# A change to a kernel

A Trainium2 kernel in raw Bass. Each change is traced through the code before it is run; then its result is given, and at the end why.

## The inputs

From the reference program:

~~~python
kernel_name = 'mk_seq_postln_d1_jaxref_r4_920df3'
_drawn_inputs = setup_inputs
def setup_inputs(seed: int=0):
    np.random.seed(seed)
    _w = jnp.asarray
    def _L0_attn_setup():
        import jax, jax.numpy as jnp
        import numpy as np
        B, T, C, H = (2, 512, 256, 16)
        HS = C // H
        def _rope_cos_sin(t, hs):
            pos = jnp.arange(t, dtype=jnp.float32)[:, None]
            i = jnp.arange(1, hs // 2 + 1, dtype=jnp.float32)[None]
            theta = 1.0 / 10000.0 ** (2.0 * (i - 1.0) / hs)
            ang = pos * theta
            return (jnp.cos(ang), jnp.sin(ang))
        def _apply_rope(u, cos, sin):
            u2 = u.reshape(*u.shape[:-1], HS // 2, 2)
            x0, x1 = (u2[..., 0], u2[..., 1])
            c = cos[None, None]
            s = sin[None, None]
            r0 = x0 * c - x1 * s
            r1 = x0 * s + x1 * c
            return jnp.stack([r0, r1], axis=-1).reshape(u.shape)
        key = jax.random.key(seed)
        ks = jax.random.split(key, 5)
        return {'x': jax.random.normal(ks[0], (B, T, C), dtype=jnp.float32), 'W_qkv': jax.random.normal(ks[1], (C, 3 * C), dtype=jnp.float32) * 0.02, 'b_qkv': jax.random.normal(ks[2], (3 * C,), dtype=jnp.float32) * 0.02, 'W_proj': jax.random.normal(ks[3], (C, C), dtype=jnp.float32) * 0.02, 'b_proj': jax.random.normal(ks[4], (C,), dtype=jnp.float32) * 0.02}
    _L0_attn_in = _L0_attn_setup()
    def _L0_ffn_setup():
        import jax, jax.numpy as jnp
        import numpy as np
        B, S, D = (4, 512, 256)
        E = 8
        DFF = 1024
        CAP_FACTOR = 1.25
        key = jax.random.key(seed)
        ks = jax.random.split(key, 4)
        std_gate = float(np.sqrt(0.1 / D))
        inputs = jax.random.normal(ks[0], (B, S, D), dtype=jnp.float32)
        gate_w = jax.random.normal(ks[1], (E, D), dtype=jnp.float32) * std_gate
        w1 = jax.random.normal(ks[2], (E, D, DFF), dtype=jnp.float32) * (1.0 / np.sqrt(D))
        b1 = jnp.zeros((E, DFF), dtype=jnp.float32)
        w2 = jax.random.normal(ks[3], (E, DFF, D), dtype=jnp.float32) * (1.0 / np.sqrt(DFF))
        b2 = jnp.zeros((E, D), dtype=jnp.float32)
        return {'inputs': inputs, 'gate_w': gate_w, 'w1': w1, 'b1': b1, 'w2': w2, 'b2': b2}
    _L0_ffn_in = _L0_ffn_setup()
    _d = {'L0_attn_x': _L0_attn_in['x'], 'L0_attn_W_qkv': _L0_attn_in['W_qkv'], 'L0_attn_b_qkv': _L0_attn_in['b_qkv'], 'L0_attn_W_proj': _L0_attn_in['W_proj'], 'L0_attn_b_proj': _L0_attn_in['b_proj'], 'L0_ffn_gate_w': _L0_ffn_in['gate_w'], 'L0_ffn_w1': _L0_ffn_in['w1'], 'L0_ffn_b1': _L0_ffn_in['b1'], 'L0_ffn_w2': _L0_ffn_in['w2'], 'L0_ffn_b2': _L0_ffn_in['b2']}
    _x0 = _d['L0_attn_x']
    _d['L0_attn_x'] = jax.random.normal(jax.random.fold_in(jax.random.key(seed), 1), (2, 2048, 256), dtype=_x0.dtype)
    del _x0
    return _d
def setup_inputs(seed=0):
    import zlib
    import numpy as np
    out = dict(_drawn_inputs(seed))
    spreads = {'L0_ffn_b1': (0.0, 0.569), 'L0_ffn_b2': (0.0, 0.406)}
    factors = {'L0_attn_W_qkv': 6.14, 'L0_attn_b_qkv': 4.281, 'L0_attn_W_proj': 3.342}
    for name, (base, spread) in spreads.items():
        noise = np.random.default_rng([zlib.crc32(name.encode()), seed]).standard_normal(out[name].shape)
        drawn = base * np.exp(spread * noise) if base else spread * noise
        out[name] = jnp.asarray(drawn.astype(out[name].dtype))
    for name, factor in factors.items():
        out[name] = (out[name] * factor).astype(out[name].dtype)
    return out
~~~

## The kernel

This version passes the check below. Parts that the changes do not touch are left out, as marked.

~~~python
import math
from contextlib import ExitStack
import numpy as np
import concourse.bass as bass
from concourse import mybir
F32 = mybir.dt.float32
BF16 = mybir.dt.bfloat16
F32R = mybir.dt.float32r
U32 = mybir.dt.uint32
ALU = mybir.AluOpType
ACT = mybir.ActivationFunctionType
AX = mybir.AxisListType
P = 128
B, T, C, H = 2, 2048, 256, 16
HS = C // H
KT = C // P
E, DFF = 8, 1024
CAP = math.ceil(1.25 * B * T / E)
CHUNK = 512
NCH = T // CHUNK
TPC = CHUNK // P
# ... lines 22 to 33 stand in the diff
LOWEST = -3.0e38
def in_register(engine, value):
    return value if isinstance(value, int) else engine.to_reg(value)
def project_qkv(nc, x, wqk, wv, bqk, bv2, rope_cos, rope_sin, ident, no_rows, pieces_d, v_d, slots_d):
    with ExitStack() as ctx:
        def sb(name, shape, dt=F32):
            return ctx.enter_context(nc.sbuf_tensor(name, shape, dt))
        def ps(name, shape, dt=F32):
            return ctx.enter_context(nc.psum_tensor(name, shape, dt))
        def sem(name):
            return ctx.enter_context(nc.semaphore(name))
        wqk_s = sb("wqk_s", [P, KT, 2 * C])
        wv_s = sb("wv_s", [P, KT, C])
        bqk_s = sb("bqk_s", [P, QKG])
        bv_s = sb("bv_s", [P, 2, C])
        cos_s = sb("cos_s", [P, T])
        sin_s = sb("sin_s", [P, T])
        id_s = sb("p1_id", [P, P])
        xin = [sb(f"xin{i}", [P, TPC, C]) for i in range(2)]
        xT = [sb(f"xT{i}", [P, KT, CHUNK]) for i in range(2)]
        raw = [sb(f"raw{i}", [P, QKG, CHUNK]) for i in range(2)]
# ... lines 55 to 63 stand in the diff
        psV = ps("psV", [P, TPC, C])
        id_loaded = sem("id_loaded")
        wqk_loaded = sem("wqk_loaded")
        wv_loaded = sem("wv_loaded")
        rope_loaded = [sem(f"rope_loaded_{part}") for part in ("first", "rest")]
# ... lines 69 to 74 left out
        rotated = sem("rotated")
        rot_scaled = sem("rot_scaled")
# ... lines 77 to 84 stand in the diff
        slots_filled = sem("slots_filled")
        pieces_stored = [sem(f"pieces_stored{i}") for i in range(2)]
        v_stored = [sem(f"v_stored{i}") for i in range(2)]
        primed = (*pieces_stored, raw_ready, v_ready, xT_ready, *v_stored, *x_turned)
        block = ctx.enter_context(nc.Block())
        @block.sync
# ... lines 91 to 96 stand in the diff
                sp.dma_start(xin[c % 2][:], x[b, c]).then_inc(x_loaded[c % 2], 16)
            def store(b, c):
                done = (NCH * b + c + 1)
# ... lines 100 to 108 stand in the diff
            sp.dma_start(bqk_s[:], bqk).then_inc(wqk_loaded, 16)
            for part, cols in enumerate((slice(0, CHUNK), slice(CHUNK, T))):
                sp.dma_start(cos_s[:, cols], rope_cos[:, cols]).then_inc(rope_loaded[part], 16)
                sp.dma_start(sin_s[:, cols], rope_sin[:, cols]).then_inc(rope_loaded[part], 16)
# ... lines 113 to 129 left out
            for i in range(2):
                sp.wait_ge(pieces_stored[i], 1 + 16 * NPIECE * B * NCH // 2)
                sp.wait_ge(v_stored[i], 1 + 16 * B * NCH // 2)
        @block.tensor
        def _(pe):
# ... lines 135 to 144 left out
            def project_qk(b, c):
                i, n = c % 2, NCH * b + c
                pe.wait_ge(xT_ready, 1 + KT * (n + 1))
                pe.wait_ge(raw_ready, 1 + QKG * n)
# ... lines 149 to 175 left out
            batch(B - 1, True)
        @block.scalar
        def _(act):
            def turn(b, c):
                i = c % 2
                act.wait_ge(x_turned[i], 1 + 2 * b + c // 2 + 1)
                for kt in range(KT):
# ... lines 183 to 188 stand in the diff
            def cut_hi(b, c, g):
                i, n = c % 2, NCH * b + c
                if g == 0:
# ... lines 192 to 201 stand in the diff
                    for g in range(QKG):
                        if g + 1 < QKG:
                            evacuate(b, c, g + 1)
                        elif c + 1 < NCH:
                            turn(b, c + 1)
# ... lines 207 to 215 stand in the diff
                batch(b, False)
            batch(B - 1, True)
        @block.vector
        def _(dve):
            for i in range(2):
                nc.vector.memset(vt[i][:], 1.0).then_inc(ones_set, 1)
            dve.wait_ge(ones_set, 2)
            dve.wait_ge(wv_loaded, 32)
            swap = [r ^ 1 for r in range(32)]
            def rope(b, c, g):
                i, n, cols = c % 2, NCH * b + c, slice(c * CHUNK, (c + 1) * CHUNK)
                done = QKG * n + g + 1
                raws = in_register(dve, 1 + done)
# ... lines 229 to 236 stand in the diff
                dve.wait_ge(cos_scaled, done)
# ... lines 238 to 249 stand in the diff
                        rope(b, c, g)
                    dve.wait_ge(v_stored[c % 2], 1 + 16 * (2 * b + c // 2))
                    for half in range(2):
                        dve.wait_ge(v_projected, 2 * (NCH * b + c) + half + 1)
                        tiles = slice(2 * half, 2 * half + 2)
                        nc.vector.tensor_tensor(vt[c % 2][:, tiles, :, 0:HS],
# ... lines 256 to 263 stand in the diff
                i, n, cols = c % 2, NCH * b + c, slice(c * CHUNK, (c + 1) * CHUNK)
                done = in_register(pool, 1 + QKG * n + g + 1)
                pool.wait_ge(rope_loaded[min(c, 1)], 32)
                pool.wait_ge(raw_ready, done)
                nc.gpsimd.tensor_tensor(xcos[i][:, g, :], raw[i][:, g, :], cos_s[:, cols],
# ... lines 269 to 276 stand in the diff
                    pool.wait_ge(pieces_stored[c % 2], 1 + 16 * NPIECE * (2 * b + c // 2))
                    for g in range(QKG):
# ... lines 279 to 281 left out
                    for g in range(QKG - 2, QKG):
                        cut_low(b, c, g)
ORDER = range(NCH - 1, -1, -1)
STEPS = [(c, kb, max(0, kb * P - c * CHUNK)) for c in ORDER for kb in range(TPC * (c + 1))]
NSTEP = len(STEPS)
LAST = [max(n for n, s in enumerate(STEPS) if s[0] == c) for c in range(NCH)]
DIAG = [n for n, (c, kb, _) in enumerate(STEPS) if kb >= TPC * c]
NQT = T // P
# ... lines 290 to 296 stand in the diff
EARLY_EACH = 4
def max_plan():
    steps = range(FIRST_MAX, END_MAX)
    width = [CHUNK - STEPS[n][2] for n in steps]
    total, jobs = sum(width), [w for *_, w, _ in MAXJOBS]
    plan, m, seen, early = {}, EARLY, 0, sum(jobs[:EARLY])
    for n, w in zip(steps, width):
        seen += w
        start = m
        while m < NMAX and sum(jobs[:m + 1]) - early <= seen / total * (sum(jobs) - early) + 1e-6:
            m += 1
        plan[n] = range(start, m)
    assert m == NMAX
    return plan
PLAN = max_plan()
# ... lines 312 to 341 stand in the diff
        scores_ready = [sem(f"scores_ready{p}") for p in range(2)]
        exp_done = [sem(f"exp_done{p}") for p in range(2)]
        masked = sem("masked")
        pv_done = [sem(f"pv_done{i}") for i in range(2)]
        o_copied = sem("o_copied")
        o_stored = [sem(f"o_stored{i}") for i in range(2)]
# ... lines 348 to 356 stand in the diff
        def _(sp):
            for semaphore in primed:
                sp.sem_inc(semaphore, 1)
# ... lines 360 to 376 stand in the diff
                sp.wait_ge(o_copied, copied)
                sp.dma_start(o_d[NCH * b + c, g], o_s[c % 2][:]).then_inc(o_stored[c % 2], 16)
            def unit(u, b, g, i, ahead, two_ahead):
                for c in ORDER:
                    if c == 1 and ahead:
                        sp.wait_ge(ring_read, NRING * (u + 2))
                        load_max(1 - i)
                    store_o(u, b, g, c)
                    if two_ahead:
                        load_chunk(two_ahead[0], two_ahead[1], i, c)
# ... lines 387 to 397 stand in the diff
            with sp.Fori(0, half) as k:
# ... lines 399 to 401 left out
            with sp.Fori(0, half - 1) as k:
                for i in range(2):
                    unit(2 * k + NG + i, 1, 2 * k + i, i, True, (1, 2 * k + 2 + i))
            unit(UNITS - 2, B - 1, NG - 2, 0, True, None)
            unit(UNITS - 1, B - 1, NG - 1, 1, False, None)
            for i in range(2):
                sp.wait_ge(o_stored[i], 1 + 16 * UNITS * NCH // 2)
        @block.tensor
        def _(pe):
            def score_step(u, i, n, after=()):
                c, kb, off = STEPS[n]
# ... lines 413 to 422 stand in the diff
                        after[p]()
            def pv_step(u, i, n):
                c, kb, off = STEPS[n]
                for p in range(2):
                    pe.wait_ge(exp_done[p], NSTEP * u + n + 1)
                if n in DIAG:
                    pe.wait_ge(masked, len(DIAG) * u + DIAG.index(n) + 1)
                if kb == 0:
                    pe.wait_ge(o_copied, 1 + NCH * u + NCH - 1 - c)
                for j in range(HPU):
                    last = nc.tensor.matmul(out_p[j * VW:(j + 1) * VW, off:CHUNK],
                                            v_s[i][:, kb, j * VW:(j + 1) * VW], probs[n % 2][:, j, off:CHUNK],
                                            start=(kb == 0), stop=(n == LAST[c]))
                last.then_inc(pv_done[n % 2], 1)
            def max_job(u, i, m):
# ... lines 438 to 458 stand in the diff
                    max_job(u, i, m)
            def unit(u, i, uses, ahead):
                for n in range(1, NSTEP):
                    if ahead and n == TURN_AT:
                        turn_maxima(u + 1)
                    if ahead == 2 and n in EARLY_PLAN:
                        unit_, i_, uses_, jobs = u + 2, i, uses[0] + 1, EARLY_PLAN[n]
                    else:
                        unit_, i_, uses_, jobs = u + 1, 1 - i, uses[1], PLAN[n] if ahead and n in PLAN else range(0)
                    score_step(u, i, n, (lambda: maxima(unit_, i_, uses_, jobs[0:1]),
                                         lambda: maxima(unit_, i_, uses_, jobs[1:3])))
                    if n == 1:
                        pe.wait_ge(v_loaded[i], 16 * uses[0])
                    pv_step(u, i, n - 1)
                    maxima(unit_, i_, uses_, jobs[3:])
# ... lines 474 to 488 stand in the diff
                unit(2 * k + 1, 1, (k + 1, k + 2), 2)
# ... lines 490 to 492 left out
        def _(act):
            def exp_step(u, n):
                off = STEPS[n][2]
                for p in range(2):
                    act.wait_ge(scores_ready[p], NSTEP * u + n + 1)
                    if p == 0:
                        act.wait_ge(pv_done[n % 2], 1 + (NSTEP // 2) * u + n // 2)
                    nc.scalar.activation(probs[n % 2][:, 2 * p:2 * p + 2, off:CHUNK], scores[p][:, :, off:CHUNK],
                                         ACT.Exp, scale=SCALE).then_inc(exp_done[p], 1)
            def copy_o(u, c):
                n = LAST[c]
                act.wait_ge(pv_done[n % 2], 1 + (NSTEP // 2) * u + n // 2 + 1)
                act.wait_ge(o_stored[c % 2], 1 + 16 * (2 * u + (NCH - 1 - c) // 2))
                nc.scalar.activation(o_s[c % 2][:], out_p[:], ACT.Copy).then_inc(o_copied, 1)
# ... lines 507 to 518 left out
            unit(UNITS - 1, False)
# ... lines 520 to 526 stand in the diff
                qt, t, j, w, diag = MAXJOBS[m]
                out = part_max[:, qt, j, t:t + 1]
                if diag:
                    full = in_register(dve, NRING * u + m + 1)
                    read = in_register(dve, NRING * u + m - 3)
                    dve.wait_ge(const_loaded, 32)
                    dve.wait_ge(ring_full, full)
                    if not (isinstance(u, int) and u == 0 and m < 4):
                        dve.wait_ge(ring_read, read)
                    nc.vector.tensor_tensor_reduce(out=scratch[:, j, 0:w], in0=ring[m % 3][:, 0:w],
                                                   in1=mask_s[:, CHUNK - w:CHUNK], scale=1.0, scalar=LOWEST,
                                                   op0=ALU.add, op1=ALU.max, accum_out=out).then_inc(ring_read, 1)
                else:
                    dve.wait_ge(ring_full, NRING * u + m + 1)
# ... lines 541 to 563 stand in the diff
            with dve.Fori(1, UNITS) as u:
                for m in range(NMAX):
                    read_max(u, m)
# ... lines 567 to 574 stand in the diff
                    done = in_register(pool, NSTEP * u + n + 1)
                    pool.wait_ge(const_loaded, 32)
                    for p in range(2):
                        pool.wait_ge(exp_done[p], done)
                    block_ = probs[n % 2][:, :, off:off + P]
                    nc.gpsimd.affine_select(out=block_, in_=block_, compare_op=ALU.is_ge, fill=0.0, base=0,
                                            pattern=[[0, HPU], [1, P]], channel_multiplier=-1).then_inc(masked, 1)
RW = C + 4
# ... lines 583 to 585 left out
NBLK = CAP // P
FT = DFF // P
assert CAP == NBLK * P
def project_and_gate(nc, x, o_d, wproj, bproj, gate, ident, before, ones, prefer, slot_base, tok0, slots_d, out_d,
                     w_whole, w_first):
    with ExitStack() as ctx:
        def sb(name, shape, dt=F32):
            return ctx.enter_context(nc.sbuf_tensor(name, shape, dt))
        def ps(name, shape, dt=F32):
            return ctx.enter_context(nc.psum_tensor(name, shape, dt))
        def sem(name):
            return ctx.enter_context(nc.semaphore(name))
# ... lines 598 to 600 left out
        id_s = sb("p3_id", [P, P])
        before_s = sb("before_s", [P, P], BF16)
        ones_s = sb("ones_s", [P, P], BF16)
# ... lines 604 to 624 left out
        rows = [sb(f"rows{i}", [P, TPC, RW]) for i in range(2)]
# ... lines 626 to 688 left out
        def _(sp):
            for semaphore in primed:
                sp.sem_inc(semaphore, 1)
            def load(n, i):
                sp.dma_start(o_s[i][:], o_d[n]).then_inc(loaded[i], 16)
                sp.dma_start(x_s[i][:], x[n]).then_inc(loaded[i], 16)
            def load_two_ahead(n, i):
                turned, summed = in_register(sp, TPC * (n + 1)), in_register(sp, n + 1)
                sp.wait_ge(w_loaded, 16 * (n_w - 1))
                sp.wait_ge(o_turned, turned)
                sp.wait_ge(xb_ready, summed)
                load(n + 2, i)
            def store(n, i):
                done = in_register(sp, 1 + TPC * (n + 1))
                sp.wait_ge(w_loaded, 16 * (n_w - 1))
                sp.wait_ge(plain_ready, done)
# ... lines 705 to 814 left out
        def _(act):
            act.wait_ge(w_loaded, 16 * (n_w - 1))
            act.wait_ge(set_up, 2)
            def copy_yT(n, t):
                act.wait_ge(y_turned, TPC * n + t + 1)
                nc.scalar.activation(yT[t % 2][:], psB[:], ACT.Copy).then_inc(yT_ready, 1)
# ... lines 821 to 825 left out
            def copy_x1T(n):
                act.wait_ge(x1_turned, n + 1)
                for kt in range(KT):
                    nc.scalar.activation(x1T[:, kt, :], psD[:, kt, :], ACT.Copy).then_inc(x1T_ready, 1)
# ... lines 830 to 860 left out
        def _(dve):
            nc.vector.memset(eps_s[:], EPS).then_inc(set_up, 1)
            nc.vector.memset(count_s[:], 0.0).then_inc(set_up, 1)
            for i in range(2):
                nc.vector.memset(rows[i][:, :, C:RW], 0.0).then_inc(set_up, 1)
            dve.wait_ge(set_up, 4)
            dve.wait_ge(w_loaded, 16 * (n_w - 1))
            def normalise(n, t):
# ... lines 869 to 871 left out
                nc.vector.reciprocal(rden[t % 2][:], heads[:, :, HS]).then_inc(den_ready, 1)
                dve.wait_ge(den_ready, m + 1)
                nc.vector.tensor_tensor(y_s[t % 2][:], heads[:, :, 0:HS],
                                        rden[t % 2][:].unsqueeze(2).to_broadcast([P, H, HS]),
                                        ALU.mult).then_inc(y_ready, 1)
            def residual(n, i, t):
# ... lines 878 to 885 left out
                done = in_register(dve, m + 1)
                dve.wait_ge(set_up, 4)
                dve.wait_ge(stat_ready, done)
# ... lines 889 to 979 left out
        def _(pool):
# ... lines 981 to 989 left out
            def send(n, i):
                done = in_register(pool, 1 + (n + 1))
# ... lines 992 to 1009 left out
def experts(nc, slots_d, w_whole, w1, b1, w2, b2, ident, out_d):
    with ExitStack() as ctx:
        def sb(name, shape, dt=F32):
            return ctx.enter_context(nc.sbuf_tensor(name, shape, dt))
        def ps(name, shape, dt=F32):
            return ctx.enter_context(nc.psum_tensor(name, shape, dt))
        def sem(name):
            return ctx.enter_context(nc.semaphore(name))
        id_s = sb("p4_id", [P, P])
# ... lines 1019 to 1050 left out
        const_loaded = sem("p4_const")
# ... lines 1052 to 1056 left out
        turned = sem("turned")
# ... lines 1058 to 1075 left out
        def _(sp):
# ... lines 1077 to 1082 left out
            sp.dma_start(id_s[:], ident).then_inc(const_loaded, 16)
# ... lines 1084 to 1087 left out
            with sp.Fori(0, E // 2 - 1) as k:
                for i in range(2):
# ... lines 1090 to 1092 left out
                    sp.wait_ge(const_loaded, 16)
                    sp.wait_ge(z_ready, used)
                    load_rows(e + 2, i)
                    sp.wait_ge(const_loaded, 16)
# ... lines 1097 to 1099 left out
        def _(pe):
            def turn(e, i, uses, groups):
                if groups[0] == 0:
                    pe.wait_ge(xe_loaded[i], 48 * uses)
                for s in groups:
# ... lines 1105 to 1110 left out
                    last.then_inc(turned, 1)
            def up(e, i):
                pe.wait_ge(w_lo_ready, NCUT * e + NCUT // 2)
                pe.wait_ge(x_lo_ready, NT * (e + 1))
                for ft in range(FT):
                    cols = slice(ft * P, (ft + 1) * P)
                    if not (isinstance(e, int) and e == 0 and ft < 2):
                        pe.wait_ge(relu_done, 2 * FT * e + 2 * (ft - 1))
                    for part, (b0, b1_) in enumerate(PARTS):
                        out = psH[2 * (ft % 2) + part][:, 0:(b1_ - b0) * P]
                        for kt in range(KT):
                            hi, lo = (x[i][:].rearrange("p (b k) q -> p b k q", k=KT)[:, b0:b1_, kt, :]
# ... lines 1123 to 1145 left out
            pe.wait_ge(const_loaded, 16)
# ... lines 1147 to 1157 left out
        def _(act):
            def take_turn(e, i, groups):
                for s in groups:
                    group = TURNS[s]
                    act.wait_ge(turned, NT * e + s + 1)
                    nc.scalar.activation(x_hi[i][:, 4 * s:4 * s + len(group), :].rearrange("p a q -> p (a q)"),
                                         psX[s % 2][:, 0:len(group) * P], ACT.Copy).then_inc(x_hi_ready, 1)
# ... lines 1165 to 1173 left out
            def cut_weights(e, i, piece):
# ... lines 1175 to 1177 left out
                nc.scalar.activation(w_hi[i][m][:, part, :], w_whole[m][:, part, :],
                                     ACT.Copy).then_inc(w_hi_ready, 1)
# ... lines 1180 to 1202 left out
        def _(dve):
            nc.vector.memset(eps_s[:], EPS).then_inc(eps_set, 1)
            def cut_rows(e, i, groups):
                for s in groups:
                    group = TURNS[s]
                    dve.wait_ge(x_hi_ready, NT * e + s + 1)
                    hi, lo = (x[i][:, 4 * s:4 * s + len(group), :].rearrange("p a q -> p (a q)") for x in (x_hi, x_lo))
                    nc.vector.tensor_tensor(lo, psX[s % 2][:, 0:len(group) * P], hi, ALU.subtract).then_inc(x_lo_ready, 1)
            def cut_hidden(e):
                for ft in range(FT):
# ... lines 1213 to 1215 left out
                    nc.vector.tensor_tensor(h_lo[:, ft, :], h_whole[ft % 2][:], h_hi[:, ft, :],
                                            ALU.subtract).then_inc(h_lo_ready, 1)
            def combine(e, i, blk):
# ... lines 1219 to 1222 left out
                nc.vector.scalar_tensor_tensor(z[h][:], eo[h][:], xe[i][:, blk, PROB:PROB + 1],
                                               xe[i][:, blk, 0:C], ALU.mult, ALU.add).then_inc(z_ready, 1)
                dve.wait_ge(z_ready, n + 1)
                nc.vector.bn_stats(stats[h][:], z[h][:]).then_inc(stat_ready, 1)
                done = in_register(dve, n + 1)
                dve.wait_ge(eps_set, 1)
                dve.wait_ge(stat_ready, done)
                nc.vector.bn_aggr(mv[h][:], stats[h][:]).then_inc(mv_ready, 1)
            def norm(e, i, blk):
# ... lines 1232 to 1235 left out
                nc.vector.tensor_scalar(fin[i][:, blk, :], z[h][:], mv[h][:, 0:1], rstd[h][:, 0:1],
                                        ALU.subtract, ALU.mult).then_inc(fin_ready, 1)
            def finish(e, i, uses, last=False):
                dve.wait_ge(xe_loaded[i], 48 * uses)
                dve.wait_ge(sent[i], 16 + 16 * NBLK * (uses - 1))
# ... lines 1241 to 1248 left out
            for piece, (m, part) in enumerate(CUTS):
                dve.wait_ge(w_hi_ready, piece + 1)
                nc.vector.tensor_tensor(w_lo[0][m][:, part, :], w_whole[m][:, part, :], w_hi[0][m][:, part, :],
                                        ALU.subtract).then_inc(w_lo_ready, 1)
# ... lines 1253 to 1263 left out
        def _(pool):
            for i in range(2):
                nc.gpsimd.dma_start(primer[i:i + 1, :], ident[i:i + 1, :]).then_inc(sent[i], 16)
            def cut_weights(e, i, piece):
                pool.wait_ge(w_hi_ready, NCUT * e + piece + 1)
                m, part = CUTS[piece]
                nc.gpsimd.tensor_tensor(w_lo[i][m][:, part, :], w_whole[m][:, part, :], w_hi[i][m][:, part, :],
                                        ALU.subtract).then_inc(w_lo_ready, 1)
            def expert(e, i, last):
                for blk in range(NBLK):
                    if blk < NCUT and not last:
                        cut_weights(e + 1, 1 - i, blk)
                    done = in_register(pool, NBLK * e + blk + 1)
# ... lines 1277 to 1279 left out
                    pool.wait_ge(fin_ready, done)
# ... lines 1281 to 1291 left out
def constants():
    bf = mybir.dt.np(BF16)
    row = np.arange(P)
# ... lines 1295 to 1298 left out
    causal = np.zeros((P, CHUNK), np.float32)
    causal[:, CHUNK - P:] = np.where(row[:, None] >= row[None], 0.0, LOWEST)
    no_row = np.zeros((P, RW), np.float32)
    no_row[:, TOKEN] = NOWHERE
    eye = np.eye(P, dtype=np.float32)
    return {
        "rope_cos": np.cos(angle).astype(np.float32),
        "rope_sin": (np.sin(angle) * sign).astype(np.float32),
# ... lines 1307 to 1313 stand in the diff
        "slot_base": np.broadcast_to((CAP * np.arange(E)).astype(np.float32), (P, TPC, E)).copy(),
        "tok0": (row[:, None] + P * np.arange(TPC)[None]).astype(np.float32),
    }
def program(nc, a, out, scratch):
    x = a["x"].rearrange("b (c t p) d -> b c p t d", t=TPC, p=P)
    pieces, v, o, slots = scratch
    project_qkv(nc, x, a["wqk"].rearrange("(k p) n -> p k n", p=P), a["wv"].rearrange("(k p) n -> p k n", p=P),
                a["bqk"], a["bv2"], a["rope_cos"], a["rope_sin"], a["ident"],
                a["no_row"].unsqueeze(1).to_broadcast([P, E * NBLK, RW]),
# ... lines 1323 to 1330 stand in the diff
        w_whole = (w1_whole, w2_whole)
        project_and_gate(nc, x.rearrange("b c p t d -> (b c) p t d"), o.rearrange("n g p q -> n p g q"),
                         a["wproj"].rearrange("(k p) n -> p k n", p=P), a["bproj"],
                         a["gate"].rearrange("(k p) e -> p k e", p=P), a["ident"], a["before"], a["ones16"],
                         a["prefer"], a["slot_base"], a["tok0"], slots,
                         out.rearrange("b (c t p) d -> (b c) p t d", t=TPC, p=P), w_whole, (w1[0], w2[0]))
        experts(nc, slots.rearrange("(e n p) w -> e p n w", e=E, p=P), w_whole, w1, a["b1"], w2, a["b2"],
                a["ident"], out.rearrange("b t d -> (b t) d"))
def kernel(L0_attn_x, L0_attn_W_qkv, L0_attn_b_qkv, L0_attn_W_proj, L0_attn_b_proj, L0_ffn_gate_w,
# ... lines 1340 to 1359 left out
    arrays = {k: np.ascontiguousarray(a) for k, a in arrays.items()}
    nc = bacc.Bacc("TRN2", target_bir_lowering=False, num_devices=1)
# ... lines 1362 to 1368 stand in the diff
~~~

## The check

Each version is built for the chip and then run in the instruction-level simulator with its race detector on. The run must end, and the outputs must be finite and agree with the reference within bounds. A version can fail by a data race, a semaphore race, a deadlock, NaN or inf, wrong values, a read of memory that it has not written, or a refusal by the build. The simulator fills memory that was never written with NaN and refuses most reads of bytes that still belong to an earlier tile.

## Change 1, to the kernel above

~~~diff
--- before.py
+++ after.py
@@ -22,12 +22,15 @@
 QKG = 2 * C // P
 SCALE = 1.0 / math.sqrt(HS)
 EPS = 1e-5
-TERMS = [(0, 0), (0, 1), (1, 0), (1, 1), (0, 2), (2, 0)]
+TERMS = [(0, 0), (0, 1), (1, 0)]
 NTERM = len(TERMS)
 SROWS = NTERM * HS
-NPIECE = 3
+NPIECE = 2
 KROWS = SROWS + NPIECE
 HPU = 4
+HALF = P // 2
+NPAIR = HPU // 2
+assert KROWS <= HALF
 NG = H // HPU
 UNITS = B * NG
 VW = 2 * HS
@@ -55,9 +58,8 @@
         rot = [sb(f"rot{i}", [P, QKG, CHUNK]) for i in range(2)]
         rots = [sb(f"rots{i}", [P, QKG, CHUNK]) for i in range(2)]
         xcos = [sb(f"xcos{i}", [P, QKG, CHUNK]) for i in range(2)]
-        hi = [sb(f"hi{i}", [P, QKG, CHUNK], BF16) for i in range(2)]
-        mid = [sb(f"mid{i}", [P, QKG, CHUNK], BF16) for i in range(2)]
-        low = [sb(f"low{i}", [P, QKG, CHUNK], BF16) for i in range(2)]
+        hi = [sb(f"hi{i}", [P, QKG, CHUNK], F32R) for i in range(2)]
+        low = [sb(f"low{i}", [P, QKG, CHUNK], F32R) for i in range(2)]
         vt = [sb(f"vt{i}", [P, TPC, H, VW]) for i in range(2)]
         psT = ps("psT", [P, KT, CHUNK])
         psP = ps("psP", [P, QKG, CHUNK])
@@ -77,8 +79,6 @@
         cos_scaled = sem("cos_scaled")
         roped = sem("roped")
         hi_ready = sem("hi_ready")
-        rest_ready = sem("rest_ready")
-        mid_ready = sem("mid_ready")
         low_ready = sem("low_ready")
         ones_set = sem("ones_set")
         v_ready = sem("v_ready")
@@ -91,6 +91,7 @@
         def _(sp):
             for semaphore in primed:
                 sp.sem_inc(semaphore, 1)
+            sp.sem_inc(low_ready, 2 * QKG)
             def load_x(b, c):
                 k = 2 * b + c // 2
                 sp.wait_ge(x_turned[c % 2], 1 + k)
@@ -100,9 +101,9 @@
                 cols = slice(c * CHUNK, (c + 1) * CHUNK)
                 sp.wait_ge(v_ready, 1 + 2 * done)
                 sp.dma_start(v_d[b, c], vt[c % 2][:].rearrange("p t h w -> p t (h w)")).then_inc(v_stored[c % 2], 16)
-                for n, (ready, piece) in enumerate(((hi_ready, hi), (mid_ready, mid), (low_ready, low))):
-                    sp.wait_ge(ready, QKG * done)
-                    sp.dma_start(pieces_d[b, n, :, :, cols], piece[c % 2][:]).then_inc(pieces_stored[c % 2], 16)
+                for n, (ready, piece, start) in enumerate(((hi_ready, hi, 0), (low_ready, low, 2 * QKG))):
+                    sp.wait_ge(ready, start + QKG * done)
+                    sp.dma_start(pieces_d[b, n, :, :, cols], piece[c % 2][:].bitcast(F32)).then_inc(pieces_stored[c % 2], 16)
             sp.dma_start(id_s[:], ident).then_inc(id_loaded, 16)
             sp.dma_start(xin[0][:], x[0, 0]).then_inc(x_loaded[0], 16)
             sp.dma_start(wqk_s[:], wqk).then_inc(wqk_loaded, 16)
@@ -183,6 +184,8 @@
                     nc.scalar.activation(xT[i][:, kt, :], psT[:, kt, :], ACT.Copy).then_inc(xT_ready, 1)
             def evacuate(b, c, g):
                 i, n = c % 2, NCH * b + c
+                if g == 0:
+                    act.wait_ge(low_ready, QKG * (n + 1))
                 act.wait_ge(qk_projected, QKG * n + g + 1)
                 nc.scalar.activation(raw[i][:, g, :], psP[:, g, :], ACT.Identity,
                                      bias=bqk_s[:, g:g + 1]).then_inc(raw_ready, 1)
@@ -192,10 +195,6 @@
                     act.wait_ge(pieces_stored[i], 1 + 16 * NPIECE * (2 * b + c // 2))
                 act.wait_ge(roped, QKG * n + g + 1)
                 nc.scalar.activation(hi[i][:, g, :], raw[i][:, g, :], ACT.Copy).then_inc(hi_ready, 1)
-            def cut_mid(b, c, g):
-                i, n = c % 2, NCH * b + c
-                act.wait_ge(rest_ready, QKG * n + g + 1)
-                nc.scalar.activation(mid[i][:, g, :], rots[i][:, g, :], ACT.Copy).then_inc(mid_ready, 1)
             def batch(b, last_one):
                 for c in range(NCH):
                     evacuate(b, c, 0)
@@ -207,9 +206,6 @@
                         elif not last_one:
                             turn(b + 1, 0)
                         cut_hi(b, c, g)
-                        if g:
-                            cut_mid(b, c, g - 1)
-                    cut_mid(b, c, QKG - 1)
             turn(0, 0)
             act.wait_ge(wqk_loaded, 32)
             with act.Fori(0, B - 1) as b:
@@ -229,8 +225,6 @@
                 dve.wait_ge(rope_loaded[min(c, 1)], 32)
                 dve.wait_ge(raw_ready, raws)
                 nc.vector.stream_shuffle(rot[i][:, g, :], raw[i][:, g, :], mask=swap).then_inc(rotated, 1)
-                if g:
-                    rest(b, c, g - 1)
                 dve.wait_ge(rotated, done)
                 nc.vector.tensor_tensor(rots[i][:, g, :], rot[i][:, g, :], sin_s[:, cols],
                                         ALU.mult).then_inc(rot_scaled, 1)
@@ -238,12 +232,6 @@
                 dve.wait_ge(rot_scaled, done)
                 nc.vector.tensor_tensor(raw[i][:, g, :], xcos[i][:, g, :], rots[i][:, g, :],
                                         ALU.add).then_inc(roped, 1)
-            def rest(b, c, g):
-                i, done = c % 2, QKG * (NCH * b + c) + g + 1
-                dve.wait_ge(hi_ready, done)
-                dve.wait_ge(roped, done)
-                nc.vector.tensor_tensor(rots[i][:, g, :], raw[i][:, g, :], hi[i][:, g, :],
-                                        ALU.subtract).then_inc(rest_ready, 1)
             with dve.Fori(0, B) as b:
                 for c in range(NCH):
                     for g in range(QKG):
@@ -256,8 +244,6 @@
                                                 psV[:, tiles, :].rearrange("p t (h d) -> p t h d", d=HS),
                                                 bv_s[:].rearrange("p t (h d) -> p t h d", d=HS),
                                                 ALU.add).then_inc(v_ready, 1)
-                        if half == 0:
-                            rest(b, c, QKG - 1)
         @block.gpsimd
         def _(pool):
             def scale_cos(b, c, g):
@@ -269,8 +255,8 @@
                                         ALU.mult).then_inc(cos_scaled, 1)
             def cut_low(b, c, g):
                 i, n = c % 2, NCH * b + c
-                pool.wait_ge(mid_ready, QKG * n + g + 1)
-                nc.gpsimd.tensor_tensor(low[i][:, g, :], rots[i][:, g, :], mid[i][:, g, :],
+                pool.wait_ge(hi_ready, QKG * n + g + 1)
+                nc.gpsimd.tensor_tensor(low[i][:, g, :], raw[i][:, g, :], hi[i][:, g, :],
                                         ALU.subtract).then_inc(low_ready, 1)
             with pool.Fori(0, B) as b:
                 for c in range(NCH):
@@ -290,7 +276,6 @@
 MAXJOBS = [(i, t, j, min(CHUNK, (i + 1) * P - t * CHUNK), t == i // TPC)
            for t in ORDER for i in range(TPC * t, NQT) for j in range(HPU)]
 NMAX = len(MAXJOBS)
-TURNED = (slice(0, 2), slice(2, 4))
 NRING = NMAX + 2
 assert NRING % 3 == 0 and NSTEP % 2 == 0
 EARLY, FIRST_MAX, END_MAX, TURN_AT = 20, 1, 33, 35
@@ -312,30 +297,30 @@
 EARLY_PLAN = {n: range(min(EARLY, EARLY_EACH * k), min(EARLY, EARLY_EACH * (k + 1)))
               for k, n in enumerate(range(TURN_AT, NSTEP))}
 EARLY_REST = range(min(EARLY, EARLY_EACH * (NSTEP - TURN_AT)), EARLY)
-def attention(nc, pieces_d, v_d, causal, ident16, o_d):
+def attention(nc, pieces_d, v_d, causal, ident, o_d):
     with ExitStack() as ctx:
         def sb(name, shape, dt=F32):
             return ctx.enter_context(nc.sbuf_tensor(name, shape, dt))
         def sem(name):
             return ctx.enter_context(nc.semaphore(name))
-        q_stack = [sb(f"q_stack{i}", [P, HPU, T], BF16) for i in range(2)]
-        k_stack = [sb(f"k_stack{i}", [P, HPU, T], BF16) for i in range(2)]
+        q_stack = [sb(f"q_stack{i}", [P, NPAIR, T], F32R) for i in range(2)]
+        k_stack = [sb(f"k_stack{i}", [P, NPAIR, T], F32R) for i in range(2)]
         v_s = [sb(f"v_s{i}", [P, NQT, HPU * VW]) for i in range(2)]
         probs = [sb(f"probs{i}", [P, HPU, CHUNK]) for i in range(2)]
         o_s = [sb(f"o_s{i}", [P, CHUNK]) for i in range(2)]
         mask_s = sb("mask_s", [P, CHUNK])
-        id16 = sb("id16", [P, P], BF16)
+        id_s = sb("p2_id", [P, P])
+        ones_s = sb("p2_ones", [P // 4, P])
         scratch = sb("scratch", [P, HPU, CHUNK])
         part_max = sb("part_max", [P, NQT, HPU, NCH])
-        row_max = sb("row_max", [P, HPU, NQT])
-        max_rest = sb("max_rest", [P, HPU, NQT])
-        max_pieces = sb("max_pieces", [P, NPIECE + 1, HPU, NQT], BF16)
-        max_rows = sb("max_rows", [P, 2, P], BF16)
+        row_max = sb("row_max", [P, P])
+        max_rows = [sb(f"max_rows_{piece}", [HPU * NQT, P], F32R) for piece in ("hi", "lo")]
         scores = [ctx.enter_context(nc.psum_tensor(f"scores{p}", [P, 2, CHUNK], F32)) for p in range(2)]
         ring = [ctx.enter_context(nc.psum_tensor(f"ring{i}", [P, CHUNK], F32)) for i in range(3)]
         out_p = ctx.enter_context(nc.psum_tensor("out_p", [P, CHUNK], F32))
         const_loaded = sem("const_loaded")
-        ones_set = sem("ones_row_set")
+        ones_set = sem("ones_set")
+        ones_loaded = sem("ones_loaded")
         maxima_set = sem("maxima_set")
         stack_loaded = [[sem(f"stack{i}_loaded{c}") for c in range(NCH)] for i in range(2)]
         v_loaded = [sem(f"v_loaded{i}") for i in range(2)]
@@ -348,9 +333,8 @@
         ring_full = sem("ring_full")
         ring_read = sem("ring_read")
         fold = sem("fold")
-        pieces_ready = sem("pieces_ready")
+        max_hi_ready = sem("max_hi_ready")
         max_loaded = [sem(f"max_loaded{i}") for i in range(2)]
-        N_FOLD = 4
         primed = (o_copied, *o_stored, *pv_done)
         block = ctx.enter_context(nc.Block())
         @block.sync
@@ -360,17 +344,25 @@
             def load_chunk(b, g, i, c):
                 cols = slice(c * CHUNK, (c + 1) * CHUNK)
                 for r, (qp, kp) in enumerate(TERMS):
-                    rows = slice(r * HS, (r + 1) * HS)
-                    for stack, side, piece in ((q_stack, 0, qp), (k_stack, 1, kp)):
-                        sp.dma_start(stack[i][rows, :, cols],
-                                     pieces_d[b, piece, side, g, :, :, cols]).then_inc(stack_loaded[i][c], 16)
+                    for par in range(2):
+                        rows = slice(par * HALF + r * HS, par * HALF + (r + 1) * HS)
+                        for stack, side, piece in ((q_stack, 0, qp), (k_stack, 1, kp)):
+                            sp.dma_start(stack[i][rows, :, cols].bitcast(F32),
+                                         pieces_d[b, piece, side, g, par, :, :, cols]).then_inc(stack_loaded[i][c], 16)
             def load_v(b, g, i):
                 sp.dma_start(v_s[i][:], v_d[b, :, :, :, g]).then_inc(v_loaded[i], 16)
             def load_max(i):
                 for pc in range(NPIECE):
-                    at = (pc % 2) * HPU * NQT
-                    sp.dma_start(q_stack[i][SROWS + pc:SROWS + pc + 1],
-                                 max_rows[at:at + HPU * NQT, pc // 2, :]).then_inc(max_loaded[i], 16)
+                    for par in range(2):
+                        row = par * HALF + SROWS + pc
+                        sp.dma_start(q_stack[i][row:row + 1].bitcast(F32),
+                                     max_rows[pc][par * NPAIR * NQT:(par + 1) * NPAIR * NQT, :].bitcast(F32)
+                                     ).then_inc(max_loaded[i], 16)
+            def load_ones(i):
+                for pc in range(NPIECE):
+                    for par in range(2):
+                        row = par * HALF + SROWS + pc
+                        sp.dma_start(k_stack[i][row:row + 1].bitcast(F32), ones_s[:]).then_inc(ones_loaded, 16)
             def store_o(u, b, g, c):
                 copied = in_register(sp, 1 + NCH * u + NCH - c)
                 sp.wait_ge(const_loaded, 32)
@@ -387,11 +379,14 @@
                 if two_ahead:
                     load_v(two_ahead[0], two_ahead[1], i)
             sp.dma_start(mask_s[:], causal).then_inc(const_loaded, 16)
-            sp.dma_start(id16[:], ident16).then_inc(const_loaded, 16)
+            sp.dma_start(id_s[:], ident).then_inc(const_loaded, 16)
             for i in range(2):
                 for c in ORDER:
                     load_chunk(0, i, i, c)
                 load_v(0, i, i)
+            sp.wait_ge(ones_set, 1)
+            for i in range(2):
+                load_ones(i)
             sp.wait_ge(ring_read, NRING)
             load_max(0)
             half = NG // 2
@@ -413,10 +408,10 @@
                 for p in range(2):
                     pe.wait_ge(exp_done[p], NSTEP * u + n)
                     for hh in range(2):
-                        j = 2 * p + hh
+                        rows = slice(hh * HALF, hh * HALF + KROWS)
                         last = nc.tensor.matmul(scores[p][:, hh, off:CHUNK],
-                                                k_stack[i][0:KROWS, j, kb * P:(kb + 1) * P],
-                                                q_stack[i][0:KROWS, j, c * CHUNK + off:(c + 1) * CHUNK],
+                                                k_stack[i][rows, p, kb * P:(kb + 1) * P],
+                                                q_stack[i][rows, p, c * CHUNK + off:(c + 1) * CHUNK],
                                                 start=True, stop=True)
                     last.then_inc(scores_ready[p], 1)
                     if after:
@@ -438,21 +433,18 @@
                 qt, t, j, w, _ = MAXJOBS[m]
                 if not (isinstance(u, int) and u == 0 and m < 3):
                     pe.wait_ge(ring_read, NRING * u + m - 2)
-                nc.tensor.matmul(ring[m % 3][:, 0:w], q_stack[i][0:SROWS, j, qt * P:(qt + 1) * P],
-                                 k_stack[i][0:SROWS, j, t * CHUNK:t * CHUNK + w],
+                rows = slice(j % 2 * HALF, j % 2 * HALF + SROWS)
+                nc.tensor.matmul(ring[m % 3][:, 0:w], q_stack[i][rows, j // 2, qt * P:(qt + 1) * P],
+                                 k_stack[i][rows, j // 2, t * CHUNK:t * CHUNK + w],
                                  start=True, stop=True).then_inc(ring_full, 1)
             def wait_chunk(i, m, uses):
                 qt, t, j, _, _ = MAXJOBS[m]
                 if (qt, j) == (TPC * t, 0):
-                    pe.wait_ge(stack_loaded[i][t], 16 * 2 * NTERM * uses)
+                    pe.wait_ge(stack_loaded[i][t], 16 * 4 * NTERM * uses)
             def turn_maxima(u):
-                pe.wait_ge(pieces_ready, u + 1)
-                for s, pieces in enumerate(TURNED):
-                    m = NMAX + s
-                    pe.wait_ge(ring_read, NRING * u + m - 2)
-                    nc.tensor.transpose(ring[m % 3][:, 0:P // 2].bitcast(BF16),
-                                        max_pieces[:, pieces].rearrange("p c j i -> p (c j i)"),
-                                        id16[:]).then_inc(ring_full, 1)
+                pe.wait_ge(fold, u + 1)
+                pe.wait_ge(ring_read, NRING * u + NMAX - 2)
+                nc.tensor.transpose(ring[NMAX % 3][:, 0:P], row_max[:], id_s[:]).then_inc(ring_full, 2)
             def maxima(u, i, uses, jobs):
                 for m in jobs:
                     wait_chunk(i, m, uses)
@@ -474,15 +466,15 @@
                 if ahead == 2:
                     maxima(u + 2, i, uses[0] + 1, EARLY_REST)
                 if ahead:
-                    pe.wait_ge(max_loaded[1 - i], 16 * NPIECE * uses[1])
+                    pe.wait_ge(max_loaded[1 - i], 16 * 2 * NPIECE * uses[1])
                     score_step(u + 1, 1 - i, 0)
                 pv_step(u, i, NSTEP - 1)
             pe.wait_ge(const_loaded, 32)
             maxima(0, 0, 1, range(NMAX))
             turn_maxima(0)
             maxima(1, 1, 1, range(EARLY))
-            pe.wait_ge(ones_set, 2)
-            pe.wait_ge(max_loaded[0], 16 * NPIECE)
+            pe.wait_ge(ones_loaded, 16 * 2 * 2 * NPIECE)
+            pe.wait_ge(max_loaded[0], 16 * 2 * NPIECE)
             score_step(0, 0, 0)
             with pe.Fori(0, UNITS // 2 - 1) as k:
                 unit(2 * k, 0, (k + 1, k + 1), 2)
@@ -520,7 +512,8 @@
         @block.vector
         def _(dve):
             nc.vector.memset(part_max[:], LOWEST).then_inc(maxima_set, 1)
-            nc.vector.memset(max_pieces[:], 0.0).then_inc(maxima_set, 1)
+            nc.vector.memset(row_max[:], 0.0).then_inc(maxima_set, 1)
+            nc.vector.memset(ones_s[:], 1.0).then_inc(ones_set, 1)
             dve.wait_ge(maxima_set, 2)
             dve.wait_ge(const_loaded, 32)
             def read_max(u, m):
@@ -541,23 +534,15 @@
                     nc.vector.tensor_reduce(out, ring[m % 3][:, 0:w], axis=AX.X, op=ALU.max).then_inc(ring_read, 1)
             def fold_maxima(u):
                 dve.wait_ge(ring_read, NRING * u + NMAX)
-                nc.vector.tensor_reduce(row_max[:].rearrange("p j i -> p i j"), part_max[:], axis=AX.X,
+                nc.vector.tensor_reduce(row_max[:, 0:HPU * NQT].rearrange("p (r s i) -> p i s r", r=2, s=NPAIR),
+                                        part_max[:].rearrange("p i (s r) c -> p i s r c", r=2), axis=AX.X,
                                         op=ALU.max).then_inc(fold, 1)
-                dve.wait_ge(fold, N_FOLD * u + 1)
-                nc.vector.tensor_scalar(max_pieces[:, 0], row_max[:], -1.0, None, ALU.mult).then_inc(fold, 1)
-                dve.wait_ge(fold, N_FOLD * u + 2)
-                nc.vector.scalar_tensor_tensor(max_rest[:], row_max[:], -1.0, max_pieces[:, 0],
-                                               ALU.mult, ALU.subtract).then_inc(fold, 1)
-                dve.wait_ge(fold, N_FOLD * u + 3)
-                nc.vector.tensor_copy(max_pieces[:, 1], max_rest[:]).then_inc(fold, 1)
-                dve.wait_ge(fold, N_FOLD * u + 4)
-                nc.vector.tensor_tensor(max_pieces[:, 2], max_rest[:], max_pieces[:, 1],
-                                        ALU.subtract).then_inc(pieces_ready, 1)
-                for s in range(2):
-                    m = NMAX + s
-                    dve.wait_ge(ring_full, NRING * u + m + 1)
-                    nc.vector.tensor_copy(max_rows[:, s, :],
-                                          ring[m % 3][:, 0:P // 2].bitcast(BF16)).then_inc(ring_read, 1)
+                dve.wait_ge(ring_full, NRING * u + NMAX + 1)
+                turned = ring[NMAX % 3][0:HPU * NQT, 0:P]
+                nc.vector.tensor_scalar(max_rows[0][:], turned, -1.0, None, ALU.mult).then_inc(max_hi_ready, 1)
+                dve.wait_ge(max_hi_ready, u + 1)
+                nc.vector.scalar_tensor_tensor(max_rows[1][:], turned, -1.0, max_rows[0][:],
+                                               ALU.mult, ALU.subtract).then_inc(ring_read, 2)
             for m in range(NMAX):
                 read_max(0, m)
             fold_maxima(0)
@@ -567,8 +552,6 @@
                 fold_maxima(u)
         @block.gpsimd
         def _(pool):
-            for i in range(2):
-                nc.gpsimd.memset(k_stack[i][SROWS:KROWS], 1.0).then_inc(ones_set, 1)
             with pool.Fori(0, UNITS) as u:
                 for d, n in enumerate(DIAG):
                     off = STEPS[n][2]
@@ -1307,7 +1290,6 @@
         "causal": causal,
         "no_row": no_row,
         "ident": eye,
-        "ident16": eye.astype(bf),
         "before": (row[:, None] < row[None]).astype(bf),
         "ones16": np.ones((P, P), bf),
         "prefer": np.broadcast_to((E - np.arange(E)).astype(np.float32), (P, TPC, E)).copy(),
@@ -1323,8 +1305,8 @@
                 pieces.rearrange("b n (g p) t -> b n p g t", p=P),
                 v.rearrange("b (c t p) w -> b c p t w", t=TPC, p=P),
                 slots.rearrange("(n p) w -> p n w", p=P))
-    attention(nc, pieces.rearrange("b n (s g j d) t -> b n s g d j t", s=2, g=NG, j=HPU),
-              v.rearrange("b (t p) (g w) -> b p t w g", p=P, g=NG), a["causal"], a["ident16"], o)
+    attention(nc, pieces.rearrange("b n (s g h r d) t -> b n s g r d h t", s=2, g=NG, h=NPAIR, r=2),
+              v.rearrange("b (t p) (g w) -> b p t w g", p=P, g=NG), a["causal"], a["ident"], o)
     w1, w2 = a["w1"].rearrange("e (k p) n -> e p k n", p=P), a["w2"].rearrange("e (f p) n -> e p f n", p=P)
     with (nc.sbuf_tensor("w1_whole", [P, KT, DFF], F32) as w1_whole,
           nc.sbuf_tensor("w2_whole", [P, FT, C], F32) as w2_whole):
@@ -1362,7 +1344,7 @@
     a = {k: nc.dram_tensor(k, v.shape, mybir.dt.from_np(v.dtype), kind="ExternalInput").ap() for k, v in arrays.items()}
     out = nc.dram_tensor("out", [B, T, C], F32, kind="ExternalOutput").ap()
     scratch = [nc.dram_tensor(n, s, dt, kind="Internal").ap() for n, s, dt in (
-        ("pieces_d", [B, NPIECE, 2 * C, T], BF16), ("v_d", [B, T, H * VW], F32),
+        ("pieces_d", [B, NPIECE, 2 * C, T], F32), ("v_d", [B, T, H * VW], F32),
         ("o_d", [B * NCH, NG, P, CHUNK], F32), ("slots_d", [E * CAP, RW], F32))]
     program(nc, a, out, scratch)
     return run_bass_kernel_spmd(nc, [arrays], core_ids=[0]).results[0]["out"]
~~~

### Trace

1. Hunks in order.
 - Constants: TERMS 6→3, NPIECE 3→2, SROWS 48, KROWS 50; new HALF 64, NPAIR 2.
 - `hi`, `low` become F32R; `mid`, `rest_ready`, `mid_ready` go.
 - SP primes `low_ready` by 8 and stores two pieces.
 - ACT gains a `low_ready` wait and loses `cut_mid`; DVE loses `rest`; Pool's `cut_low` reads `raw` and `hi`.
 - `TURNED` goes. Attention stacks become [P, 2, T] F32R; there are new `id_s`, `ones_s`, `row_max` [P, P], two `max_rows`, `ones_loaded` and `max_hi_ready`.
 - SP: loads by parity, `load_max`, `load_ones`.
 - PE: matmuls at rows 0 or 64, stack count, one transpose, new waits.
 - DVE: memsets and a shorter fold. Pool memsets go.
 - `ident16` goes; the pieces rearrange and DRAM dtype change.

2. Priming of `low_ready`. SP does `sp.sem_inc(low_ready, 2 * QKG)`, which is 8. ACT at chunk n waits `QKG * (n + 1)`.
 - n=0 needs 4. Pool cannot have incremented yet, because its cut depends on this evacuation, so only SP's 8 meets it.
 - n=1 needs 8, also SP's. n=2 needs 12: 8 plus the four cuts of chunk 0, the last user of `raw[0]`. n=7 needs 32: 8 plus 24, so chunks 0 to 5 are cut.
 - SP's store waits `start + QKG * done`: 12 for chunk 0, 40 for chunk 7.
 - Pool is the only other incrementer, so no wait is met by the wrong increments.

3. Lifetime of the phase 1 buffers.
 - `raw[i]` is now read by Pool after `hi_ready`; ACT raises that after `act.wait_ge(roped, ...)`, so Pool sees roped data. The overwrite two chunks later sits behind step 2's wait.
 - `hi[i]` is overwritten after the `pieces_stored` wait of 1+32·(2b+c//2) (two stores of 16 each). Pool's read of the old `hi` completed before the evacuation's wait.
 - `rot`, `rots` and `xcos` have lost the `rest`/`cut_mid` waits. Their next writes follow `raw_ready` of chunk n+2, which follows `low_ready`, `hi_ready` and `roped` of chunk n. The last readers, the DVE operations, are therefore complete.

4. Is there a cycle in phase 1? ACT's evacuation of chunk n needs Pool's cuts of n−2. Those need ACT's `cut_hi` of n−2, issued earlier, and stores of n−4. SP's store of n−4 needs `v_ready`, hi and low of n−4 only. The interleaving of `scale_cos` and the early cuts is in lines left out. The printed tail `for g in range(QKG - 2, QKG)` completes the chunk's cuts before the next chunk. No edge points forward.

5. Phase 1 operands. `hi`/`low` grow to 8192 bytes each per buffer. The printed sum is about 156,000 bytes of roughly 212,992, far from the limit. Pool reads and writes only SBUF. The stores bitcast F32R to F32 into an F32 DRAM tensor, so they involve no cast; the Trainium skill's DMA page says that a float32r destination always casts and that casting needs the GpSimd queue. The bitcasts on SP destinations avoid that.

6. Layout of the loads. The source `(s g h r d)` indexed by b, piece, side, g, par leaves [d, h, t] = [16, 2, 512]; the destination `stack[i][rows, :, cols]` is the same shape. Head j = 2h+r. Scores use pair p and rows hh, j = 2p+hh; max jobs use rows `j % 2` and pair `j // 2`. These agree. Each chunk issues 3·2·2 = 12 DMAs, 192 increments; the wait is `16 * 4 * NTERM * uses` = 192·uses. Rows 0–47 and 64–111 are written before use; 50–63 and 114–127 are never read.

7. Row tiles. Parity 0 starts at partition 0 and parity 1 at 64, a legal row position. The Trainium skill's PSUM page warns that different row tiles must not write one bank at once.
 - Scores: `scores[p][:, hh, ...]` is 512 fp32 per hh, so each parity has its own bank.
 - Ring: consecutive jobs use banks m%3. Job m+3 flips parity in the same bank, but waits `ring_read` ≥ NRING·u+m+1, that is, job m read.
 - `out_p` takes only full-row matmuls. No pair overlaps.

8. Ring counts. NMAX = 4·(4+8+12+16) = 160, NRING = 162. The transpose is in bank 160%3 = 1. It waits `fold`, which follows all 160 reads. It raises `ring_full` by 2 to 162; the last DVE instruction raises `ring_read` from 160 to 162.
 - Next unit, job 0: needs 160, bank 0, last user job 159. Read.
 - Job 1: needs 161, met only at 162, when the transposed bank has been read by both DVE instructions.
 - Job 2: needs 162, bank 2, last user job 158.
 - DVE for job 0 of unit 1 waits `ring_full` ≥ 163, beyond the jump.

 Counts hold for the middle and last units, since both jumps are 2 per unit. The overview lists compute semaphores as stepping by 1. Is a step of 2 refused? No printed build check says so, and the Trainium skill does not say that a builder rejects it; it stays as risk.

9. Fold. Input `p i (s r) c` is [P, 16, 2, 2, 4], its outer free dimensions contiguous; output `p i s r` has three free dimensions with steps 1, 16, 32. This fits the four step/count pairs that the SBUF page gives an operand. Column = r·32+s·16+i. After the transpose row r·32+s·16+i holds 128 queries; `load_max` takes rows par·32 to par·32+31, 4096 values, into [1, 2, 2048] in order s, t. Correct.
 - Columns 64–127 of `row_max` come from the memset, ordered by `maxima_set` 2 before any fold. The transpose thus reads written, finite data.
 - The identity is `id_s` in F32, behind `const_loaded` 32.
 - `tensor_scalar` reads PSUM; `scalar_tensor_tensor` has one PSUM input and one SBUF input, both starting at partition 0. `max_hi_ready` ≥ u+1 orders the same-engine read of `max_rows[0]`.

10. Reuse across units. `row_max` is rewritten after DVE has waited for the earlier transpose's `ring_full`. `part_max` is rewritten after that same wait, which follows `fold`. `max_rows` for unit u+2 is written after the transpose that PE issues in unit u+1; PE waited `max_loaded[1 - i]` at the end of unit u, so `load_max` has finished reading. That count is 4 DMAs, 64 per use, and the wait is `16 * 2 * NPIECE * uses` = 64·uses.

11. Ones rows. DVE memsets `ones_s` and raises `ones_set` to 1; SP waits 1 and issues 8 DMAs, 128 increments; PE waits `16 * 2 * 2 * NPIECE` = 128 before the first score. Each moves 32·128 = 4096 values into [1, 2, 2048]. Rows 48, 49, 112, 113 are outside every later `load_chunk`. DVE's memset precedes its waits, so SP cannot be stuck there.

12. Values. Each product keeps hi·hi, hi·lo, lo·hi; the dropped lo·lo term is of second order in the F32R rounding. The negated maximum is a hi and lo pair times one. The maxima come from the same three products, so the exponent of an unmasked score stays near or below zero. The Trainium skill does not give the mantissa width of float32r, so the exact error is not settled, but two pieces leave a small residue.

13. Names. The attention semaphore becomes "ones_set", which phase 1 also uses. The first is released by its ExitStack before the second is created; whether a builder objects to a repeated name is not shown. Both operands of each stack matmul are F32R, with fp32 output of at most 512 columns. `F32R` was already imported and appears in no printed line of the old kernel, so left-out lines may use it.

14. Weighing. No race, count mismatch, unwritten read or wrong index survived. The riskiest new access is ACT's overwrite of `raw` against Pool's late read, closed by `act.wait_ge(low_ready, QKG * (n + 1))`; next is the bank 1 transpose, closed by the paired steps of 2. Remaining risk is a build refusal (steps of 2, the repeated name, F32R filled by DMA) or precision. The forecast is a pass.

Verdict before the run: it passes the check (chance of passing: 76 in 100).

### Result

The version passed the check. It also gave the right result on a Trainium2 chip.

## Why change 1 passed

A near version failed with a data race:

~~~text
PsumBankConflict: PSUM bank conflict (core 0): DVE READ(ring1) and the earlier PE WRITE(ring1) both use PSUM bank 5, partitions 0-31, and nothing orders them: the earlier instruction is PE instruction #355 and engine DVE is only synchronized with PE instructions through #353.
Prior Instruction I-2106 :  PE Matmult wait:S[ring_read]>=160 out=[dt.float32@ring1_set:[[512, 128], [1, 128]]] in=[dt.float32r@k_stack1_set+263680:[[4096, 48], [1, 128]], dt.float32r@q_stack1_set+263680:[[4096, 48], [1, 128]]] start_tensor_calc=True stop_tensor_calc=True tile_size=(64, 128) tile_position=(64, 0)  update:S[ring_full]++1
[cut]
~~~

From that version to this one (the hunks that bear on the fault; 3 others are left out):

~~~diff
--- before.py
+++ after.py
@@ -277,6 +277,6 @@
            for t in ORDER for i in range(TPC * t, NQT) for j in range(HPU)]
 NMAX = len(MAXJOBS)
-NRING = NMAX + 1
-assert NSTEP % 2 == 0
+NRING = NMAX + 2
+assert NRING % 3 == 0 and NSTEP % 2 == 0
 EARLY, FIRST_MAX, END_MAX, TURN_AT = 20, 1, 33, 35
 EARLY_EACH = 4
@@ -445,6 +445,5 @@
                 pe.wait_ge(fold, u + 1)
                 pe.wait_ge(ring_read, NRING * u + NMAX - 2)
-                nc.tensor.transpose(ring[NMAX % 3][0:HPU * NQT, 0:P], row_max[:].rearrange("p r s i -> p (r s i)"),
-                                    id_s[:]).then_inc(ring_full, 1)
+                nc.tensor.transpose(ring[NMAX % 3][:, 0:P], row_max[:], id_s[:]).then_inc(ring_full, 2)
             def maxima(u, i, uses, jobs):
                 for m in jobs:
@@ -543,5 +543,5 @@
                 dve.wait_ge(max_hi_ready, u + 1)
                 nc.vector.scalar_tensor_tensor(max_rows[1][:], turned, -1.0, max_rows[0][:],
-                                               ALU.mult, ALU.subtract).then_inc(ring_read, 1)
+                                               ALU.mult, ALU.subtract).then_inc(ring_read, 2)
             for m in range(NMAX):
                 read_max(0, m)
~~~

The easiest place to break is the ring's reuse across units. The transpose uses `ring[NMAX % 3]`: 160 jobs put it in ring1, where job 1 of the next unit writes next. That job waits `NRING * u + m - 2`. With `NRING = NMAX + 2` the wait is 161 at u = 1; `ring_read` goes from 160 to 162 only at `scalar_tensor_tensor`, DVE's last read of `turned`. The job therefore cannot start during either read. `.then_inc(ring_full, 2)` keeps the other count in step, and 162 being a multiple of 3 lines up banks and counts.

The near version had `NRING = NMAX + 1`, 161. Job 1 of unit 1 then waited 161 + 1 - 2 = 160, the `wait:S[ring_read]>=160` of I-2106. The 160 job reads alone met it, so PE could write ring1 while DVE read the transposed maxima. The operands `k_stack1` and `q_stack1` at `tile_position=(64, 0)` fit unit 1, odd head. The DVE instruction is not named; likely `tensor_scalar` or `scalar_tensor_tensor` on `turned`.

The rule is in the message (nothing orders two engines on one bank) and in the Trainium skill's PSUM page: two engines at once on one bank and quadrant collide.

The trace in hindsight. The forecast was right. Step 8 decided it: it found the transpose in bank 1 and job 1's wait of 161, met only at 162, exactly the place where the near version broke. One side remark is false: step 13, "appears in no printed line of the old kernel"; `F32R = mybir.dt.float32r` is printed there, though no use of it is. The recounted numbers hold: 160 jobs, 162 per unit, 192, 64 and 128 increments, and about 156,000 bytes. The pass settles three open doubts for the build: steps of 2, the repeated name "ones_set", and F32R filled by DMA through bitcasts. It also settles that the two-piece precision suffices here. Step 4 rested partly on left-out lines for the interleaving of `scale_cos` and the early cuts.

To carry over. When a PSUM ring's slot is a job index modulo 3 but its waits count jobs across units, add an extra user such as a transpose only after checking that each job's wait covers the last reader of that very bank at the unit boundary, including a count padded by a double increment.
